# A change to a kernel

A Trainium2 kernel in raw Bass for eight cores. Each change is traced through the code before it is run; then its result is given, and at the end why.

## The inputs

From the reference program:

~~~python
kernel_name = 'mk_seq_postln_d1_jaxref_4096_555321'
def setup_inputs(seed: int = 0):
    np.random.seed(seed)
    _w = jnp.asarray
    def _L0_attn_setup():
        import jax, jax.numpy as jnp
        import numpy as np
        BLOCK_H = 32
        BLOCK_W = 32
        N_FEAT = 4096
        K_FEAT = 4096
        key = jax.random.key(seed)
        k1, k2, k3 = jax.random.split(key, 3)
        data = jax.random.normal(k1, (4, 1024, K_FEAT), dtype=jnp.float32)
        weight = jax.random.normal(k2, (N_FEAT, K_FEAT), dtype=jnp.float32) * 0.02
        nb, kb = (N_FEAT // BLOCK_H, K_FEAT // BLOCK_W)
        block_pattern = jax.random.randint(k3, (nb, kb), 0, 2, dtype=jnp.int32)
        mask = jnp.repeat(jnp.repeat(block_pattern, BLOCK_H, axis=0), BLOCK_W, axis=1)
        return {'data': data, 'weight': weight, 'mask': mask}
    _L0_attn_in = _L0_attn_setup()
    def _L0_ffn_setup():
        import jax, jax.numpy as jnp
        import numpy as np
        OUT, IN = (4096, 4096)
        PACKED = (OUT * IN + 1) // 2
        def _dequant_weight(weight_packed, scale, zero_point):
            low = (weight_packed & 15).astype(jnp.float32)
            high = (weight_packed >> 4 & 15).astype(jnp.float32)
            unpacked = jnp.stack([low, high], axis=1).reshape(-1)
            w = unpacked[:OUT * IN].reshape(OUT, IN)
            return (w - zero_point) * scale
        key = jax.random.key(seed)
        k1, k2, k3, k4, k5 = jax.random.split(key, 5)
        x = jax.random.normal(k1, (4, 2048, IN), dtype=jnp.float32)
        weight_packed = jax.random.randint(k2, (PACKED,), 0, 256, dtype=jnp.int32)
        scale = jax.random.uniform(k3, (OUT, 1), dtype=jnp.float32) * 0.01 + 0.0001
        zero_point = jax.random.uniform(k4, (OUT, 1), dtype=jnp.float32) * 8.0
        bias = jax.random.normal(k5, (OUT,), dtype=jnp.float32) * 0.02
        return {'x': x, 'weight_packed': weight_packed, 'scale': scale, 'zero_point': zero_point, 'bias': bias}
    _L0_ffn_in = _L0_ffn_setup()
    _d = {
        "L0_attn_data": _L0_attn_in["data"],
        "L0_attn_weight": _L0_attn_in["weight"],
        "L0_attn_mask": _L0_attn_in["mask"],
        "L0_ffn_weight_packed": _L0_ffn_in["weight_packed"],
        "L0_ffn_scale": _L0_ffn_in["scale"],
        "L0_ffn_zero_point": _L0_ffn_in["zero_point"],
        "L0_ffn_bias": _L0_ffn_in["bias"],
    }
    _x0 = _d["L0_attn_data"]
    _d["L0_attn_data"] = jax.random.normal(jax.random.fold_in(jax.random.key(seed), 1), (2, 4096, 4096), dtype=_x0.dtype)
    del _x0
    return _d
~~~

## The kernel

This version passes the check below. Parts that the changes do not touch are left out, as marked.

~~~python
import numpy as np
from contextlib import ExitStack
import concourse.bass as bass
import concourse.mybir as mybir
from concourse.bass_utils import run_bass_kernel_spmd
F32 = mybir.dt.float32
BF16 = mybir.dt.bfloat16
I32 = mybir.dt.int32
AF = mybir.ActivationFunctionType
ALU = mybir.AluOpType
AX = mybir.AxisListType
N_CORES = 8
KAPPA = 0.5 ** 0.5
def build_program(D, SC):
    assert D == 4096 and SC == 1024
    C = 32
    HW = 512
    NV0 = 1
    NCG = 8
    NCH = 8
    nc = bass.Bass("TRN2", target_bir_lowering=False,
                   dynamic_dma_scratch_size=1024)
    t_xk = nc.dram_tensor("xk", [NCG, 128, 4 * SC], F32, kind="ExternalInput")
    t_w0 = nc.dram_tensor("w0", [NCG, 128, 512 * NV0], F32, kind="ExternalInput")
    t_w2 = nc.dram_tensor("w2", [8, 128, 1024], F32, kind="ExternalInput")
    t_w1 = nc.dram_tensor("w1", [C - NV0 - 2, 2, 128, 2048], F32, kind="ExternalInput")
    t_mk = nc.dram_tensor("mk", [C, 2, 128, 2048], I32, kind="ExternalInput")
    t_pk = nc.dram_tensor("pk", [NCH, 8, 64, 2048], I32, kind="ExternalInput")
    t_szb = nc.dram_tensor("szb", [NCH, 3 * HW], F32, kind="ExternalInput")
    t_sh = nc.dram_tensor("sh", [128, 1], I32, kind="ExternalInput")
    t_out = nc.dram_tensor("out", [SC, D], F32, kind="ExternalOutput")
    with ExitStack() as st_:
        E = st_.enter_context
        xbuf = E(nc.sbuf_tensor("xbuf", [128, 2 * C * HW], BF16))
        hbuf = E(nc.sbuf_tensor("hbuf", [128, 2 * C * HW], BF16))
        ring = E(nc.sbuf_tensor("ring", [128, 20480], F32))
        acc = E(nc.sbuf_tensor("acc", [128, 3072], F32))
        ones = E(nc.sbuf_tensor("ones", [128, 128], F32))
        invd = E(nc.sbuf_tensor("invd", [128, 1], F32))
        one1 = E(nc.sbuf_tensor("one1", [128, 1], F32))
        epsk = E(nc.sbuf_tensor("epsk", [128, 1], F32))
        bmr = E(nc.sbuf_tensor("bmr", [128, 2 * 2 * C], F32))
        bm = E(nc.sbuf_tensor("bm", [128, 4 * C], F32))
        shs = E(nc.sbuf_tensor("shs", [128, 1], I32))
        epsc = E(nc.sbuf_tensor("epsc", [128, 1], F32))
        mv1 = E(nc.sbuf_tensor("mv1", [128, 16], F32))
        nv1 = E(nc.sbuf_tensor("nv1", [128, 8], F32))
        rr1 = E(nc.sbuf_tensor("rr1", [128, 8], F32))
        esum = E(nc.sbuf_tensor("esum", [128, 8], F32))
        st2 = E(nc.sbuf_tensor("st2", [128, 128], F32))
        red2 = E(nc.sbuf_tensor("red2", [128, 16], F32))
        mv2 = E(nc.sbuf_tensor("mv2", [128, 16], F32))
        nv2 = E(nc.sbuf_tensor("nv2", [128, 8], F32))
        rr2 = E(nc.sbuf_tensor("rr2", [128, 8], F32))
        nm2 = E(nc.sbuf_tensor("nm2", [128, 8], F32))
        ring_bf = ring.bitcast(BF16)
        ring_i = ring.bitcast(I32)
        hst = hbuf.bitcast(F32)
# ... lines 59 to 61 left out
        ps = [E(nc.psum_tensor("ps%d" % i, [128, HW], F32)) for i in range(8)]
        RB_WM, RB_WR, RB_MR = 0, 32768, 57344
        def f32_at(byte, n):
            return ring[:, byte // 4: byte // 4 + n]
        def i32_at(byte, n):
            return ring_i[:, byte // 4: byte // 4 + n]
        def bf_at(byte, n):
            return ring_bf[:, byte // 2: byte // 2 + n]
        def wm_w(v, c):
            o = 4096 * (v % 4) + 128 * c
            return ring_bf[:, o: o + 128]
        def xt(h, c):
            o = C * HW * h + HW * c
            return xbuf[:, o: o + HW]
        def ht(h, v):
            o = C * HW * h + HW * v
            return hbuf[:, o: o + HW]
        def slab(v):
            return bf_at(RB_WR + 1024 * v, HW) if v < 24 else bf_at(1024 * (v - 24), HW)
        def slab4(k):
            return bf_at(RB_WR + 4096 * k, 4 * HW) if k < 6 else bf_at(4096 * (k - 6), 4 * HW)
        def hct(j, n):
            o = 2 * D * (j // 2) + 2 * HW * n + j % 2
            return bass.AP(xbuf, o, [[2 * C * HW, 128], [2, HW]])
        def x2_cols(j, c0, cn):
            o = 2 * D * (j // 2) + 2 * c0 + j % 2
            return bass.AP(xbuf, o, [[2 * C * HW, 128], [2, cn]])
        def h_tok(h, v, j):
            o = C * HW * h + HW * v + 256 * (j // 2) + j % 2
            return bass.AP(hbuf, o, [[2 * C * HW, 128], [2, 128]])
        def acc_tok(o, j):
            return bass.AP(acc, o + 256 * (j // 2) + j % 2, [[3072, 128], [2, 128]])
        def stg_at(k):
            return 24576 // 4 + 1024 * (k % 2)
        def tmp(t):
            return f32_at(8192 + 2048 * t, HW)
        def fout(j, half):
            b = RB_MR if j % 2 == 0 else 16384
            return f32_at(b + 8192 * half, 2048)
        def out_cols(j, c0, cn):
            return bass.AP(t_out, D * (256 * (j // 2) + j % 2) + c0, [[2 * D, 128], [1, cn]])
        def bcrow(n, r):
            o = 1536 * (n % 2) + HW * r
            return acc[:, o: o + HW]
        def acc_s(h):
            return acc[:, HW * h: HW * (h + 1)]
        def acc_q(h):
            return acc[:, SC + HW * h: SC + HW * (h + 1)]
        def acc_e(h):
            o = 2 * D * h + 3584
            return x_f[:, o: o + HW]
        def acc_e_tok(h, j):
            o = 2 * D * h + 3584 + 256 * (j // 2) + j % 2
            return bass.AP(x_f, o, [[C * HW, 128], [2, 128]])
        def sqb(i):
            return acc[:, 2 * SC + HW * (i % 2): 2 * SC + HW * (i % 2 + 1)]
        def ures(n, j):
            return f32_at(16384 + 2048 * (j % 4), HW) if n < NCH - 1 else tmp(2 + j % 2)
        def tslot(n, j):
            return j % 4 if n < NCH - 1 else j % 2
        def junk(t):
            return bf_at(8192 + 2048 * t, HW)
        def idx(v, h):
            if v < C - 4:
                return 2 * v + h
            return 2 * (C - 4) + 4 * h + (v - (C - 4))
        vh = sorted(((v, h) for v in range(C) for h in range(2)), key=lambda a: idx(*a))
        NWC = NCG + 8 + 2 * (C - NV0 - 2)
        def wchunk(v, j):
            return NCG + 4 * (v - NV0) + j if v < NV0 + 2 else NCG + 8 + 2 * (v - NV0 - 2) + j
        ACT_MASKS = (8, 9)
        def nred(i):
            return i + 1 - sum(1 for k in ACT_MASKS if k <= i)
        def w0_at(g):
            return RB_WR + 2048 * (g % 4)
        def w2_at(j):
            return RB_WR + (8192 + 4096 * j) % 24576
        def wslot(v, j):
            return (2 * (v - NV0 - 2) + j + 2) % 3
        def wturn(v, j):
            return (2 * (v - NV0 - 2) + j) // 3
        def bank1(v, h):
            return (2 * v + h) % 8
        BANK2 = (2, 4, 6, 1, 5, 7, 0, 3)
        def sem(name):
            return E(nc.semaphore(name))
# ... lines 148 to 157 left out
        q_out = [sem("q_out%d" % i) for i in range(4)]
        s_cst = sem("s_constants")
        s_az = sem("s_acc_zeroed")
        s_red = sem("s_mask_reduced")
# ... lines 162 to 166 left out
        s_g1 = sem("s_gemm1")
        s_ev = sem("s_h_evicted")
        s_sq = sem("s_h_squared")
        s_as = sem("s_acc_sum")
        s_aq = sem("s_acc_squares")
        s_mb = sem("s_mean_bcast")
        s_st = sem("s_stats_columns")
        s_sc = sem("s_stats_scaled")
        s_nv = sem("s_negvar1")
        s_ln = sem("s_logvar1")
        s_r = sem("s_rstd1")
        s_cen = sem("s_h_centered")
        s_ea = sem("s_acc_centered")
        s_em = sem("s_centered_cols")
        s_es = sem("s_centered_sum")
# ... lines 182 to 184 left out
        s_cast = sem("s_slab_cast")
        s_slab = sem("s_slab_free")
        s_g2 = sem("s_gemm2")
        s_a, s_b, s_c, s_x2 = sem("s_epi_scaled"), sem("s_epi_zero"), sem("s_epi_res"), sem("s_epi_x2")
        s_q2 = sem("s_squares2")
        s_red2, s_mv2, s_nv2 = sem("s_sums2"), sem("s_means2"), sem("s_negvar2")
        s_ln2, s_r2, s_nm2 = sem("s_logvar2"), sem("s_rstd2"), sem("s_shift2")
        s_fa, s_fv = sem("s_final_scalar"), sem("s_final_vector")
        blk = E(nc.Block())
        @blk.sync
        def _(e):
            def load_mask(i):
                if i - 3 in ACT_MASKS:
                    e.wait_ge(s_ra, 2 * (i - 3 - ACT_MASKS[0]) + 2)
                elif i >= 3:
                    e.wait_ge(s_red, nred(i - 3))
                e.dma_start(out=i32_at(RB_MR + 8192 * (i % 3), 2048),
                            in_=t_mk.ap()[i // 2, i % 2]).then_inc(q_m[i % 3], 16)
            def load_x(g):
                if g >= 4:
                    e.wait_ge(s_xc, g - 3)
                if g < NCG - 1:
                    e.dma_start(out=hst[:, 4096 * (g % 4): 4096 * (g % 4 + 1)],
                                in_=t_xk.ap()[g]).then_inc(q_x[g % 4], 16)
                else:
                    for k in range(4):
                        o = 4096 * (g % 4) + 1024 * k
                        e.dma_start(out=hst[:, o: o + 1024],
                                    in_=t_xk.ap()[g][:, 1024 * k: 1024 * (k + 1)]
                                    ).then_inc(q_xl[k], 16)
            def load_w0(g):
                if g >= 4:
                    e.wait_ge(s_wf, g - 3)
                e.dma_start(out=f32_at(w0_at(g), 512), in_=t_w0.ap()[g]).then_inc(q_w0[g % 4], 16)
            def load_w_quarter(j):
                if j >= 4:
                    e.wait_ge(s_wf, (NCG, NCG, NCG + 1, NCG + 2)[j - 4])
                e.dma_start(out=f32_at(w2_at(j), 1024), in_=t_w2.ap()[j]).then_inc(q_w2[j], 16)
            def load_w(v, j):
                i = 2 * (v - NV0 - 2) + j
                s = wslot(v, j)
                e.wait_ge(s_wf, (NCG + 4, NCG + 6, NCG + 8)[i] if i < 3 else NCG + 8 + i - 2)
                e.dma_start(out=f32_at(RB_WR + 8192 * s, 2048),
                            in_=t_w1.ap()[v - NV0 - 2, j]).then_inc(q_w[s], 16)
            def load_rows(n):
                if n < 2:
                    e.wait_ge(s_st, 2)
                    e.wait_ge(s_mb, 2)
                    e.wait_ge(s_aq, 2 * C)
                else:
                    e.wait_ge(s_x2, 8 * (n - 1))
                e.dma_start(out=acc[:, 1536 * (n % 2): 1536 * (n % 2 + 1)],
                            in_=bass.AP(t_szb, 1536 * n, [[0, 128], [1, 1536]])
                            ).then_inc(q_bc[n % 2], 16)
# ... lines 239 to 283 left out
            for j in range(7):
                for half in range(2):
                    e.wait_ge(s_fv if half == 0 else s_fa, j + 1)
                    e.dma_start(out=out_cols(j, 2048 * half, 2048),
                                in_=fout(j, half)).then_inc(q_out[2 * (j % 2) + half], 16)
# ... lines 289 to 292 left out
            for i in range(4):
                e.wait_ge(q_out[i], 64 if i < 2 else 80)
        @blk.gpsimd
        def _(e):
            e.memset(acc[:, 0: 2 * SC], 0.0).then_inc(s_az, 1)
            e.wait_ge(s_az, 1)
            def add_stats(i):
                v, h = vh[i]
                e.wait_ge(s_ev, i + 1)
                if v > 0:
                    e.wait_ge(s_as, idx(v - 1, h) + 1)
                e.tensor_tensor(acc_s(h), acc_s(h), ht(h, v), ALU.add).then_inc(s_as, 1)
                e.wait_ge(s_sq, i + 1)
                if v > 0:
                    e.wait_ge(s_aq, idx(v - 1, h) + 1)
                e.tensor_tensor(acc_q(h), acc_q(h), sqb(i), ALU.add).then_inc(s_aq, 1)
            def add_centered(h, v):
                e.wait_ge(s_cen, C * h + v + 1)
                if v == 1:
                    e.wait_ge(s_g1, 60 + 4 * h)
                    e.tensor_tensor(acc_e(h), ht(h, 0), ht(h, 1), ALU.add).then_inc(s_ea, 1)
                else:
                    e.wait_ge(s_ea, (C - 1) * h + v - 1)
                    e.tensor_tensor(acc_e(h), acc_e(h), ht(h, v), ALU.add).then_inc(s_ea, 1)
            def scale_zero(n):
                e.wait_ge(q_bc[n % 2], 16 * (n // 2 + 1))
                e.tensor_tensor(bcrow(n, 1), bcrow(n, 1), bcrow(n, 0), ALU.mult).then_inc(s_zs, 1)
            for i in range(2 * C - 4):
                add_stats(i)
            cuts = (1, 6, 11, 12, C)
            for t in range(4):
                add_stats(2 * C - 4 + t)
                for v in range(cuts[t], cuts[t + 1]):
                    add_centered(0, v)
            scale_zero(0)
            for v in range(1, C):
                add_centered(1, v)
            for n in range(1, NCH):
                scale_zero(n)
        @blk.vector
        def _(e):
            def reduce_mask(i):
                e.wait_ge(q_m[i % 3], 16 * (i // 3 + 1))
                src = i32_at(RB_MR + 8192 * (i % 3), 2048).rearrange("p (b n) -> p b n", b=2)
                e.tensor_reduce(bmr[:, 2 * i: 2 * i + 2], src, AX.X, ALU.add).then_inc(s_red, 1)
                e.wait_ge(s_red, nred(i))
                e.tensor_scalar(bm[:, 2 * i: 2 * i + 2], bmr[:, 2 * i: 2 * i + 2],
                                0.0, None, ALU.is_gt).then_inc(s_bm, 1)
            def block_mask(i):
                e.wait_ge(s_ra, 2 * (i - ACT_MASKS[0]) + 2)
                e.tensor_scalar(bm[:, 2 * i: 2 * i + 2], bmr[:, 2 * i: 2 * i + 2],
                                0.0, None, ALU.is_gt).then_inc(s_bm, 1)
            def cast_x(g):
                e.wait_ge(q_x[g % 4], 16 * (g // 4 + 1))
                dst = bass.AP(xbuf, 4 * g * HW,
                              [[2 * C * HW, 128], [HW, 4], [C * HW, 2], [1, HW]])
                src = hst[:, 4096 * (g % 4): 4096 * (g % 4 + 1)].rearrange(
                    "p (c h s) -> p c h s", h=2, s=HW)
                e.tensor_copy(dst, src).then_inc(s_xc, 1)
            def cast_x_last(k):
                e.wait_ge(q_xl[k], 16)
                dst = bass.AP(xbuf, (4 * (NCG - 1) + k) * HW,
                              [[2 * C * HW, 128], [C * HW, 2], [1, HW]])
                o = 4096 * ((NCG - 1) % 4) + 1024 * k
                src = hst[:, o: o + 1024].rearrange("p (h s) -> p h s", s=HW)
                e.tensor_copy(dst, src).then_inc(s_xc, 1)
            def regroup_x(h, q):
                e.wait_ge(s_xc, NCG + 3)
                o = C * HW // 2 * h + 64 * q
                pat = [[C * HW, 128], [1, 64], [HW // 2, C]]
                e.transpose(bass.AP(h_i, o, pat), bass.AP(x_i, o, pat)).then_inc(s_rt, 1)
            def evict(i):
                v, h = vh[i]
                e.wait_ge(s_g1, i + 1)
                e.wait_ge(s_rt, 4 * h + 4)
                e.tensor_tensor(ht(h, v), ps[bank1(v, h)][:, 0:HW], ht(h, v),
                                ALU.add).then_inc(s_ev, 1)
            def unpack(n, k):
                i = 8 * n + k
                e.wait_ge(q_pk[i % 3], 16 * (i // 3 + 1))
                t = i32_at(RB_MR + 8192 * (i % 3), 2048)
                e.tensor_scalar(t, t, shs[:, 0:1], 15, ALU.logical_shift_right,
                                ALU.bitwise_and).then_inc(s_un, 1)
            def center(h, v):
                e.wait_ge(s_mb, h + 1)
                m = ps[3 * h][:, 0:HW]
                if v == 0:
                    e.wait_ge(s_as, 60 + 4 * h)
                    e.wait_ge(s_sq, 60 + 4 * h)
                e.scalar_tensor_tensor(ht(h, v), ht(h, v), KAPPA, m, ALU.mult,
                                       ALU.subtract).then_inc(s_cen, 1)
            def turn_h(n, h):
                k = 2 * n + h
                e.wait_ge(s_cen, C * h + 4 * n + 4)
                if k < 2:
                    e.wait_ge(s_g1, 2 * C)
                else:
                    e.wait_ge(q_tr[k - 2], 256)
                e.transpose(bass.AP(ring_i, stg_at(k), [[20480, 128], [32, 4], [128, 8], [1, 32]]),
                            bass.AP(h_i, C * HW // 2 * h + HW // 2 * 4 * n,
                                    [[C * HW, 128], [256, 4], [32, 8], [1, 32]])
                            ).then_inc(s_tp, 1)
            def stats1(h):
                b = ps[2] if h == 0 else ps[5]
                e.wait_ge(s_st, h + 1)
                e.tensor_copy(mv1[:, 8 * h: 8 * h + 8], b[:, 0:8]).then_inc(s_sc, 1)
                e.wait_ge(s_sc, 3 * h + 1)
                e.tensor_tensor(nv1[:, 4 * h: 4 * h + 4], mv1[:, 8 * h: 8 * h + 4],
                                mv1[:, 8 * h: 8 * h + 4], ALU.mult).then_inc(s_sc, 1)
                e.wait_ge(s_sc, 3 * h + 2)
                e.tensor_tensor(nv1[:, 4 * h: 4 * h + 4], nv1[:, 4 * h: 4 * h + 4],
                                mv1[:, 8 * h + 4: 8 * h + 8], ALU.subtract).then_inc(s_sc, 1)
            def centered_sum(h):
                e.wait_ge(s_em, h + 1)
                b = ps[BANK2[4 * h]]
                e.tensor_copy(esum[:, 4 * h: 4 * h + 4], b[:, 0:4]).then_inc(s_es, 1)
            def epi_scale(n, j):
                i = 8 * n + j
                e.wait_ge(s_g2, i + 1)
                e.wait_ge(q_bc[n % 2], 16 * (n // 2 + 1))
                e.wait_ge(s_r, j // 4 + 1)
                if n == NCH - 1:
                    e.wait_ge(s_q2, 8 * n if j < 2 else i - 1)
                elif i >= 4:
                    e.wait_ge(s_q2, i - 3)
                e.scalar_tensor_tensor(tmp(tslot(n, j)), ps[BANK2[j]][:, 0:HW], rr1[:, j: j + 1],
                                       bcrow(n, 0), ALU.mult, ALU.mult).then_inc(s_a, 1)
            def epi_zero(n, j):
                i = 8 * n + j
                if n == NCH - 1 and j < 2:
                    e.wait_ge(s_q2, 8 * n)
                elif n == NCH - 1:
                    e.wait_ge(s_x2, i - 1)
                elif i >= 4:
                    e.wait_ge(s_x2, i - 3)
                e.wait_ge(s_es, j // 4 + 1)
                e.wait_ge(s_zs, n + 1)
                e.wait_ge(q_tr[2 * n + j // 4], 256)
                e.scalar_tensor_tensor(ures(n, j), bcrow(n, 1), esum[:, j: j + 1], hct(j, n),
                                       ALU.mult, ALU.subtract, reverse1=True).then_inc(s_b, 1)
            def epi_res(n, j):
                e.wait_ge(s_b, 8 * n + j + 1)
                e.wait_ge(s_r, j // 4 + 1)
                e.scalar_tensor_tensor(ures(n, j), ures(n, j), rr1[:, j: j + 1], bcrow(n, 2),
                                       ALU.mult, ALU.add).then_inc(s_c, 1)
            def epi_x2(n, j):
                e.wait_ge(s_a, 8 * n + j + 1)
                e.wait_ge(s_c, 8 * n + j + 1)
                e.scalar_tensor_tensor(hct(j, n), tmp(tslot(n, j)), 1.0, ures(n, j),
                                       ALU.mult, ALU.add,
                                       accum_out=st2[:, 16 * j + n: 16 * j + n + 1]
                                       ).then_inc(s_x2, 1)
            def scale_group(n, g):
                for j in range(4 * g, 4 * g + 4):
                    epi_scale(n, j)
            def residual_group(n, g):
                for j in range(4 * g, 4 * g + 4):
                    epi_zero(n, j)
                for j in range(4 * g, 4 * g + 4):
                    epi_res(n, j)
            def x2_group(n, g):
                for j in range(4 * g, 4 * g + 4):
                    epi_x2(n, j)
            def stats2(j):
                e.wait_ge(s_q2, 8 * 7 + j + 1)
                e.wait_ge(s_x2, 8 * 7 + j + 1)
                e.tensor_reduce(red2[:, 2 * j: 2 * j + 2],
                                st2[:, 16 * j: 16 * j + 16].rearrange("p (k n) -> p k n", k=2),
                                AX.X, ALU.add).then_inc(s_red2, 1)
                e.wait_ge(s_red2, j + 1)
                e.tensor_scalar(mv2[:, 2 * j: 2 * j + 2], red2[:, 2 * j: 2 * j + 2],
                                -1.0 / D, None, ALU.mult).then_inc(s_mv2, 1)
                e.wait_ge(s_mv2, j + 1)
                e.scalar_tensor_tensor(nv2[:, j: j + 1], mv2[:, 2 * j: 2 * j + 1],
                                       mv2[:, 2 * j: 2 * j + 1], mv2[:, 2 * j + 1: 2 * j + 2],
                                       ALU.mult, ALU.add).then_inc(s_nv2, 1)
            def finish_cols(j, c0, cn):
                e.wait_ge(s_r2, j + 1)
                if j == 0:
                    e.wait_ge(s_cast, 64)
                if j >= 2:
                    e.wait_ge(q_out[2 * (j % 2)], 16 * (j // 2))
                e.tensor_scalar(fout(j, 0)[:, c0: c0 + cn], x2_cols(j, c0, cn),
                                mv2[:, 2 * j: 2 * j + 1], rr2[:, j: j + 1],
                                ALU.add, ALU.mult).then_inc(s_fv, 1)
            e.memset(ones[:], KAPPA / D).then_inc(s_cst, 1)
            e.memset(invd[:], 1.0 / D).then_inc(s_cst, 1)
            e.memset(one1[:], 1.0).then_inc(s_cst, 1)
            e.memset(epsk[:], 1e-5 * KAPPA * KAPPA).then_inc(s_cst, 1)
            e.memset(epsc[:], 1e-5).then_inc(s_cst, 1)
            for i in range(2 * NV0):
                reduce_mask(i)
            for g in range(NCG):
                if g == NCG - 1:
                    reduce_mask(2)
                    reduce_mask(3)
                    for k in range(4):
                        cast_x_last(k)
                else:
                    cast_x(g)
            regroup_x(0, 0)
# ... lines 494 to 537 left out
            evict(61)
            unpack(0, 6)
            unpack(0, 7)
            for v in range(9, 18):
                center(0, v)
            evict(62)
            stats1(0)
            for v in range(18, 27):
                center(0, v)
            evict(63)
            for v in range(27, C):
                center(0, v)
            for v in range(C):
                if v == 16:
                    stats1(1)
                center(1, v)
            turn_h(0, 0)
            turn_h(0, 1)
            for n in range(NCH - 1):
                if n > 0:
                    scale_group(n - 1, 1)
# ... lines 559 to 580 left out
                unpack(n + 1, 5)
                unpack(n + 1, 6)
                unpack(n + 1, 7)
            n = NCH - 1
            scale_group(n - 1, 1)
            x2_group(n - 1, 1)
            epi_zero(n, 0)
            epi_res(n, 0)
            for j in range(8):
                epi_scale(n, j)
                epi_x2(n, j)
                if j < 7:
                    epi_zero(n, j + 1)
                stats2(j)
                if j < 7:
                    epi_res(n, j + 1)
# ... lines 597 to 600 left out
        def _(e):
            def mask_w0(cg):
                e.wait_ge(q_w0[cg % 4], 16 * (cg // 4 + 1))
                e.wait_ge(s_bm, 2)
                for b in range(4):
                    src = f32_at(w0_at(cg) + 512 * b, 128).rearrange("p (c n) -> p c n", n=32)
                    dst = bass.AP(ring_bf, 512 * cg + 32 * b, [[40960, 128], [128, 4], [1, 32]])
                    i = e.mul(dst, src, bm[:, b: b + 1])
                i.then_inc(s_wf, 1)
            def mask_quarter(j):
                v = 1 + j // 4
                e.wait_ge(s_bm, 2 * v + 2)
                e.wait_ge(q_w2[j], 16)
                for b in range(4):
                    src = f32_at(w2_at(j) + 1024 * b, 256).rearrange("p (c n) -> p c n", n=32)
                    dst = bass.AP(ring_bf, 4096 + 1024 * j + 32 * b, [[40960, 128], [128, 8], [1, 32]])
                    i = e.mul(dst, src, bm[:, 4 * v + b: 4 * v + b + 1])
                i.then_inc(s_wf, 1)
# ... lines 619 to 632 left out
            def sum_mask(i):
                e.wait_ge(q_m[i % 3], 16 * (i // 3 + 1))
                for b in range(2):
                    o = RB_MR + 8192 * (i % 3) + 4096 * b
                    e.activation(f32_at(o, 1024), i32_at(o, 1024), AF.Copy,
                                 accum_out=bmr[:, 2 * i + b: 2 * i + b + 1]).then_inc(s_ra, 1)
            def square(i):
                v, h = vh[i]
                e.wait_ge(s_ev, i + 1)
                if i >= 2:
                    e.wait_ge(s_aq, i - 1)
                e.activation(sqb(i), ht(h, v), AF.Square).then_inc(s_sq, 1)
            def load_packed(i):
                if i < 3:
                    e.wait_ge(s_red, nred(2 * C - 1))
                else:
                    e.wait_ge(s_cast, i - 2)
                e.dma_start(out=i32_at(RB_MR + 8192 * (i % 3), 2048),
                            in_=bass.AP(t_pk, i * 64 * 2048,
                                        [[2048, 64], [0, 2], [1, 2048]])
                            ).then_inc(q_pk[i % 3], 16)
            def cast(n, k):
                i = 8 * n + k
                e.wait_ge(s_un, i + 1)
                if n == 0:
                    e.wait_ge(s_wf, NWC)
                    if k >= 6:
                        e.wait_ge(s_g1, 61)
                elif k < 7:
                    e.wait_ge(s_slab, 7 * (n - 1) + k + 1)
                else:
                    e.wait_ge(s_g2, 8 * n)
                e.copy(slab4(k), i32_at(RB_MR + 8192 * (i % 3), 2048)).then_inc(s_cast, 1)
                if i + 3 < 8 * NCH:
                    load_packed(i + 3)
            def rstd1(h):
                e.wait_ge(s_sc, 3 * h + 3)
                e.activation(nv1[:, 4 * h: 4 * h + 4], nv1[:, 4 * h: 4 * h + 4], AF.Ln,
                             bias=epsk[:], scale=-KAPPA * KAPPA).then_inc(s_ln, 1)
                e.wait_ge(s_ln, h + 1)
                e.activation(rr1[:, 4 * h: 4 * h + 4], nv1[:, 4 * h: 4 * h + 4], AF.Exp,
                             scale=-0.5).then_inc(s_r, 1)
            def square2(n, j):
                e.wait_ge(s_x2, 8 * n + j + 1)
                e.activation(junk(tslot(n, j)), hct(j, n), AF.Square,
                             accum_out=st2[:, 16 * j + 8 + n: 16 * j + 9 + n]).then_inc(s_q2, 1)
            e.wait_ge(s_cst, 5)
            for cg in range(NCG):
                mask_w0(cg)
            for j in range(8):
                mask_quarter(j)
            mask_w(3)
            sum_mask(8)
            sum_mask(9)
            mask_w(4)
            for u in range(C - 5):
                square(2 * u)
                square(2 * u + 1)
                if u + 5 < C:
                    mask_w(u + 5)
            for i in range(3):
                load_packed(i)
            square(54)
            square(55)
            square(56)
            square(57)
            cast(0, 0)
            square(58)
            cast(0, 1)
            cast(0, 2)
            square(59)
            for k in range(3, 6):
                cast(0, k)
            square(60)
            square(61)
            cast(0, 6)
            cast(0, 7)
            square(62)
            rstd1(0)
            square(63)
            rstd1(1)
            for n in range(NCH - 1):
                if n > 0:
                    for t in range(4):
                        square2(n - 1, 4 + t)
                for k in range(5):
# ... lines 719 to 721 left out
                for k in range(5, 8):
                    cast(n + 1, k)
            for t in range(4):
                square2(NCH - 2, 4 + t)
            def rstd2(j):
                e.wait_ge(s_nv2, j + 1)
                e.activation(nv2[:, j: j + 1], nv2[:, j: j + 1], AF.Ln,
                             bias=epsc[:], scale=-1.0).then_inc(s_ln2, 1)
                e.wait_ge(s_ln2, j + 1)
                e.activation(rr2[:, j: j + 1], nv2[:, j: j + 1], AF.Exp,
                             scale=-0.5).then_inc(s_r2, 1)
                e.wait_ge(s_r2, j + 1)
                e.mul(nm2[:, j: j + 1], rr2[:, j: j + 1],
                      mv2[:, 2 * j: 2 * j + 1]).then_inc(s_nm2, 1)
            def finish_half(j, c0, cn):
                e.wait_ge(s_nm2, j + 1)
                if j == 1:
                    e.wait_ge(q_tr[14], 256)
                    e.wait_ge(q_tr[15], 256)
                if j >= 2:
                    e.wait_ge(q_out[2 * (j % 2) + 1], 16 * (j // 2))
                e.activation(fout(j, 1)[:, c0: c0 + cn], x2_cols(j, 2048 + c0, cn), AF.Identity,
                             bias=nm2[:, j: j + 1], scale=rr2[:, j: j + 1]).then_inc(s_fa, 1)
            for j in range(8):
                square2(NCH - 1, j)
# ... lines 747 to 756 left out
        def _(e):
            def g1(v, c, h):
                i = e.matmul(ps[bank1(v, h)][:, 0:HW], wm_w(v, c), xt(h, c),
                             start=(c == 0), stop=(c == C - 1), skip_group_check=True)
                if c == C - 1:
                    i.then_inc(s_g1, 1)
            def run1(v, h):
                if v >= 4:
                    e.wait_ge(s_ev, idx(v - 4, h) + 1)
                for c in range(C):
                    if h == 0:
                        nc_ = 8 if v < NV0 + 2 else 16
                        if c % nc_ == 0:
                            e.wait_ge(s_wf, wchunk(v, c // nc_) + 1)
                    g1(v, c, h)
            def mean_bcast(h):
                e.wait_ge(s_as, 60 + 4 * h)
                e.matmul(ps[3 * h][:, 0:HW], ones[:], acc_s(h), start=True, stop=True,
                         skip_group_check=True).then_inc(s_mb, 1)
            def stat_cols(h):
                b = ps[2] if h == 0 else ps[5]
                e.wait_ge(s_aq, 60 + 4 * h)
                for k in range(2):
                    for j in range(4):
                        i = e.matmul(b[:, 4 * k + j: 4 * k + j + 1],
                                     acc_tok(SC * k + HW * h, j),
                                     invd[:, 0:1], start=True, stop=True,
                                     skip_group_check=True)
                i.then_inc(s_st, 1)
            def sum_cols(h):
                b = ps[BANK2[4 * h]]
                e.wait_ge(s_ea, (C - 1) * (h + 1))
                e.wait_ge(s_a, 4 * h + 1)
                for j in range(4):
                    i = e.matmul(b[:, j: j + 1], acc_e_tok(h, j),
                                 one1[:], start=True, stop=True, skip_group_check=True)
                i.then_inc(s_em, 1)
            def g2(n, j, v):
                h = j // 4
                i = e.matmul(ps[BANK2[j]][:, 0:HW], h_tok(h, v, j % 4), slab(v),
                             start=(v == 0), stop=(v == C - 1), skip_group_check=True)
                if v == C - 1:
                    i.then_inc(s_g2, 1)
                return i
            def keep_busy(n):
                for t in range(n):
                    e.matmul(ps[7][:, 0:HW], wm_w(0, t % 24), xt(t % 2, t % 24),
                             start=True, stop=True, skip_group_check=True)
            e.wait_ge(s_cst, 5)
            for cg in range(NCG):
                if cg == NCG - 1:
                    keep_busy(16)
                e.wait_ge(s_xc, cg + 1)
                e.wait_ge(s_wf, cg + 1)
                if cg < NCG - 1:
                    for c in range(4 * cg, 4 * cg + 4):
                        for v in range(NV0):
                            for h in range(2):
                                g1(v, c, h)
                else:
                    for c in range(4 * cg, 4 * cg + 4):
                        e.wait_ge(s_xc, NCG + c % 4)
                        for h in range(2):
                            g1(0, c, h)
                        if c < C - 1:
                            keep_busy(5)
            for i in range(2 * NV0, 61):
                run1(*vh[i])
            mean_bcast(0)
            run1(*vh[61])
            stat_cols(0)
            run1(*vh[62])
            run1(*vh[63])
            for n in range(NCH - 1):
                for g in range(2):
                    for v in range(C):
                        if g == 0 and v % 4 == 0:
                            e.wait_ge(s_cast, 8 * n + v // 4 + 1)
                        if n == 0:
                            e.wait_ge(s_cen, C * g + v + 1)
                        for t in range(4):
                            j = 4 * g + t
                            if v == 0:
                                if n > 0:
                                    e.wait_ge(s_a, 8 * (n - 1) + j + 1)
                                    if n == 1 and t == 0:
                                        e.wait_ge(s_es, g + 1)
                                elif g == 0:
                                    e.wait_ge(s_sc, 1)
                                    e.wait_ge(s_ev, 61)
                                else:
                                    e.wait_ge(s_sc, 4)
                                    e.wait_ge(s_ev, 64)
                                    if t == 3:
                                        e.wait_ge(s_cen, 2 * C)
                            i = g2(n, j, v)
                        if g == 1 and v % 4 == 3 and v < C - 1:
                            i.then_inc(s_slab, 1)
                        if n == 0 and g == 0 and v == 5:
                            mean_bcast(1)
                        if n == 0 and g == 0 and v == 9:
                            stat_cols(1)
                        if n == 0 and g == 1 and v == 8:
                            sum_cols(0)
                        if n == 1 and g == 0 and v == 30:
                            sum_cols(1)
            n = NCH - 1
            for j in range(8):
                e.wait_ge(s_a, 8 * (n - 1) + j + 1)
                for v in range(C):
                    if j == 0 and v % 4 == 0:
                        e.wait_ge(s_cast, 8 * n + v // 4 + 1)
                    g2(n, j, v)
    return nc
def host_prepare(D, SC, x, W, mask, packed, scale, zp, bias, n_cores):
    C = 32
# ... lines 873 to 886 left out
    szb = np.ascontiguousarray(
        np.stack([scale.reshape(-1), zp.reshape(-1), bias.reshape(-1)]).reshape(3, 8, 4, 4, 32).transpose(1, 0, 3, 2, 4)
    ).reshape(8, 1536).astype(np.float32, copy=False)
    sh = np.ascontiguousarray(((np.arange(128) % 2) * 4).astype(np.int32).reshape(128, 1))
    shared = dict(w0=w0, w2=w2, w1=w1, mk=mk, pk=pk, szb=szb, sh=sh)
    in_maps = []
    for cix in range(n_cores):
        xT = x[SC * cix: SC * (cix + 1)].T
        m = dict(shared)
        m["xk"] = np.ascontiguousarray(
            xT.reshape(128, 8, 4, SC)[kbp].transpose(1, 0, 2, 3)).reshape(8, 128, 4 * SC)
        in_maps.append(m)
    return in_maps
def kernel(L0_attn_data, L0_attn_weight, L0_attn_mask, L0_ffn_weight_packed,
           L0_ffn_scale, L0_ffn_zero_point, L0_ffn_bias):
    D = L0_attn_weight.shape[0]
    B, S, _ = L0_attn_data.shape
    SC = B * S // N_CORES
    x = np.ascontiguousarray(np.asarray(L0_attn_data, dtype=np.float32).reshape(B * S, D))
    in_maps = host_prepare(
        D, SC, x, np.asarray(L0_attn_weight, np.float32),
        np.asarray(L0_attn_mask), np.asarray(L0_ffn_weight_packed, np.int32),
        np.asarray(L0_ffn_scale, np.float32), np.asarray(L0_ffn_zero_point, np.float32),
# ... lines 910 to 916 left out
~~~

## The check

Each version is built for the chip and then run in the instruction-level simulator with its race detector on. The run must end, and the outputs must be finite and agree with the reference within bounds. A version can fail by a data race, a semaphore race, a deadlock, NaN or inf, wrong values, a read of memory that it has not written, or a refusal by the build. The simulator fills memory that was never written with NaN and refuses most reads of bytes that still belong to an earlier tile. The race detector takes semaphore waits and drains, with what follows from them, as order. Queue order serves between TensorE's matmuls and transposes, except in the row-tile case below; on another engine it does not order a compute instruction's write after an earlier compute instruction's read, whatever the distance. It also counts as data races, when nothing orders them, two engines on one PSUM bank and 32-partition quadrant, reads included; two matmuls from different row tiles of one tiling mode into one bank and quadrant; and two Pool instructions in which different Q7 cores both read or both write the same 16 partitions, the cores being counted from each operand's start partition. A wait on an engine's compute instruction covers its earlier compute instructions. Most reads of SBUF or PSUM bytes last written under another tensor's name are refused, padding included.

## Change 1, to the kernel above

~~~diff
--- before.py
+++ after.py
@@ -42,13 +42,13 @@
         bmr = E(nc.sbuf_tensor("bmr", [128, 2 * 2 * C], F32))
         bm = E(nc.sbuf_tensor("bm", [128, 4 * C], F32))
         shs = E(nc.sbuf_tensor("shs", [128, 1], I32))
-        epsc = E(nc.sbuf_tensor("epsc", [128, 1], F32))
-        mv1 = E(nc.sbuf_tensor("mv1", [128, 16], F32))
         nv1 = E(nc.sbuf_tensor("nv1", [128, 8], F32))
         rr1 = E(nc.sbuf_tensor("rr1", [128, 8], F32))
         esum = E(nc.sbuf_tensor("esum", [128, 8], F32))
         st2 = E(nc.sbuf_tensor("st2", [128, 128], F32))
         red2 = E(nc.sbuf_tensor("red2", [128, 16], F32))
+        mvp = E(nc.sbuf_tensor("mvp", [128, 16], F32))
+        eps7 = E(nc.sbuf_tensor("eps7", [128, 8], F32))
         mv2 = E(nc.sbuf_tensor("mv2", [128, 16], F32))
         nv2 = E(nc.sbuf_tensor("nv2", [128, 8], F32))
         rr2 = E(nc.sbuf_tensor("rr2", [128, 8], F32))
@@ -171,8 +171,9 @@
         s_aq = sem("s_acc_squares")
         s_mb = sem("s_mean_bcast")
         s_st = sem("s_stats_columns")
-        s_sc = sem("s_stats_scaled")
-        s_nv = sem("s_negvar1")
+        s_mc = sem("s_mean_copied")
+        s_ms = sem("s_mean_squared")
+        s_va = sem("s_acc_variance")
         s_ln = sem("s_logvar1")
         s_r = sem("s_rstd1")
         s_cen = sem("s_h_centered")
@@ -188,6 +189,7 @@
         s_a, s_b, s_c, s_x2 = sem("s_epi_scaled"), sem("s_epi_zero"), sem("s_epi_res"), sem("s_epi_x2")
         s_q2 = sem("s_squares2")
         s_red2, s_mv2, s_nv2 = sem("s_sums2"), sem("s_means2"), sem("s_negvar2")
+        s_mvp, s_e7 = sem("s_means2_partial"), sem("s_eps_squares2")
         s_ln2, s_r2, s_nm2 = sem("s_logvar2"), sem("s_rstd2"), sem("s_shift2")
         s_fa, s_fv = sem("s_final_scalar"), sem("s_final_vector")
         blk = E(nc.Block())
@@ -306,6 +308,10 @@
                 if v > 0:
                     e.wait_ge(s_aq, idx(v - 1, h) + 1)
                 e.tensor_tensor(acc_q(h), acc_q(h), sqb(i), ALU.add).then_inc(s_aq, 1)
+            def take_mean_square(h):
+                e.wait_ge(s_ms, h + 1)
+                e.wait_ge(s_aq, 60 + 4 * h)
+                e.tensor_tensor(acc_q(h), acc_q(h), acc_s(h), ALU.subtract).then_inc(s_va, 1)
             def add_centered(h, v):
                 e.wait_ge(s_cen, C * h + v + 1)
                 if v == 1:
@@ -322,8 +328,12 @@
             cuts = (1, 6, 11, 12, C)
             for t in range(4):
                 add_stats(2 * C - 4 + t)
+                if t == 1:
+                    take_mean_square(0)
                 for v in range(cuts[t], cuts[t + 1]):
                     add_centered(0, v)
+                    if v == 20:
+                        take_mean_square(1)
             scale_zero(0)
             for v in range(1, C):
                 add_centered(1, v)
@@ -392,16 +402,10 @@
                             bass.AP(h_i, C * HW // 2 * h + HW // 2 * 4 * n,
                                     [[C * HW, 128], [256, 4], [32, 8], [1, 32]])
                             ).then_inc(s_tp, 1)
-            def stats1(h):
-                b = ps[2] if h == 0 else ps[5]
-                e.wait_ge(s_st, h + 1)
-                e.tensor_copy(mv1[:, 8 * h: 8 * h + 8], b[:, 0:8]).then_inc(s_sc, 1)
-                e.wait_ge(s_sc, 3 * h + 1)
-                e.tensor_tensor(nv1[:, 4 * h: 4 * h + 4], mv1[:, 8 * h: 8 * h + 4],
-                                mv1[:, 8 * h: 8 * h + 4], ALU.mult).then_inc(s_sc, 1)
-                e.wait_ge(s_sc, 3 * h + 2)
-                e.tensor_tensor(nv1[:, 4 * h: 4 * h + 4], nv1[:, 4 * h: 4 * h + 4],
-                                mv1[:, 8 * h + 4: 8 * h + 8], ALU.subtract).then_inc(s_sc, 1)
+            def copy_mean(h):
+                e.wait_ge(s_mb, h + 1)
+                e.tensor_scalar(acc_s(h), ps[3 * h][:, 0:HW], 1.0 / KAPPA, None,
+                                ALU.mult).then_inc(s_mc, 1)
             def centered_sum(h):
                 e.wait_ge(s_em, h + 1)
                 b = ps[BANK2[4 * h]]
@@ -453,19 +457,29 @@
             def x2_group(n, g):
                 for j in range(4 * g, 4 * g + 4):
                     epi_x2(n, j)
-            def stats2(j):
-                e.wait_ge(s_q2, 8 * 7 + j + 1)
-                e.wait_ge(s_x2, 8 * 7 + j + 1)
+            def partial2(j):
+                e.wait_ge(s_q2, 8 * 6 + j + 1)
+                e.wait_ge(s_x2, 8 * 6 + j + 1)
                 e.tensor_reduce(red2[:, 2 * j: 2 * j + 2],
-                                st2[:, 16 * j: 16 * j + 16].rearrange("p (k n) -> p k n", k=2),
+                                st2[:, 16 * j: 16 * j + 16].rearrange(
+                                    "p (k n) -> p k n", k=2)[:, :, 0: 7],
                                 AX.X, ALU.add).then_inc(s_red2, 1)
                 e.wait_ge(s_red2, j + 1)
-                e.tensor_scalar(mv2[:, 2 * j: 2 * j + 2], red2[:, 2 * j: 2 * j + 2],
-                                -1.0 / D, None, ALU.mult).then_inc(s_mv2, 1)
+                e.tensor_scalar(mvp[:, 2 * j: 2 * j + 2], red2[:, 2 * j: 2 * j + 2],
+                                -1.0 / D, None, ALU.mult).then_inc(s_mvp, 1)
+                e.wait_ge(s_mvp, j + 1)
+                e.tensor_scalar(eps7[:, j: j + 1], mvp[:, 2 * j + 1: 2 * j + 2],
+                                -1.0, 1e-5, ALU.mult, ALU.add).then_inc(s_e7, 1)
+            def stats2(j):
+                e.wait_ge(s_x2, 8 * 7 + j + 1)
+                e.wait_ge(s_e7, j + 1)
+                e.tensor_scalar(mv2[:, 2 * j: 2 * j + 1], st2[:, 16 * j + 7: 16 * j + 8],
+                                -1.0 / D, mvp[:, 2 * j: 2 * j + 1],
+                                ALU.mult, ALU.add).then_inc(s_mv2, 1)
                 e.wait_ge(s_mv2, j + 1)
                 e.scalar_tensor_tensor(nv2[:, j: j + 1], mv2[:, 2 * j: 2 * j + 1],
-                                       mv2[:, 2 * j: 2 * j + 1], mv2[:, 2 * j + 1: 2 * j + 2],
-                                       ALU.mult, ALU.add).then_inc(s_nv2, 1)
+                                       mv2[:, 2 * j: 2 * j + 1], eps7[:, j: j + 1],
+                                       ALU.mult, ALU.subtract, reverse1=True).then_inc(s_nv2, 1)
             def finish_cols(j, c0, cn):
                 e.wait_ge(s_r2, j + 1)
                 if j == 0:
@@ -479,7 +493,6 @@
             e.memset(invd[:], 1.0 / D).then_inc(s_cst, 1)
             e.memset(one1[:], 1.0).then_inc(s_cst, 1)
             e.memset(epsk[:], 1e-5 * KAPPA * KAPPA).then_inc(s_cst, 1)
-            e.memset(epsc[:], 1e-5).then_inc(s_cst, 1)
             for i in range(2 * NV0):
                 reduce_mask(i)
             for g in range(NCG):
@@ -541,15 +554,15 @@
             for v in range(9, 18):
                 center(0, v)
             evict(62)
-            stats1(0)
+            copy_mean(0)
             for v in range(18, 27):
                 center(0, v)
             evict(63)
             for v in range(27, C):
                 center(0, v)
             for v in range(C):
-                if v == 16:
-                    stats1(1)
+                if v == 2:
+                    copy_mean(1)
                 center(1, v)
             turn_h(0, 0)
             turn_h(0, 1)
@@ -584,6 +597,8 @@
             n = NCH - 1
             scale_group(n - 1, 1)
             x2_group(n - 1, 1)
+            for j in range(8):
+                partial2(j)
             epi_zero(n, 0)
             epi_res(n, 0)
             for j in range(8):
@@ -666,17 +681,21 @@
                 if i + 3 < 8 * NCH:
                     load_packed(i + 3)
             def rstd1(h):
-                e.wait_ge(s_sc, 3 * h + 3)
-                e.activation(nv1[:, 4 * h: 4 * h + 4], nv1[:, 4 * h: 4 * h + 4], AF.Ln,
-                             bias=epsk[:], scale=-KAPPA * KAPPA).then_inc(s_ln, 1)
+                e.wait_ge(s_st, h + 1)
+                e.activation(nv1[:, 4 * h: 4 * h + 4], ps[5][:, 4 * h: 4 * h + 4], AF.Ln,
+                             bias=epsk[:], scale=KAPPA * KAPPA).then_inc(s_ln, 1)
                 e.wait_ge(s_ln, h + 1)
                 e.activation(rr1[:, 4 * h: 4 * h + 4], nv1[:, 4 * h: 4 * h + 4], AF.Exp,
                              scale=-0.5).then_inc(s_r, 1)
+            def square_mean(h):
+                e.wait_ge(s_mc, h + 1)
+                e.activation(acc_s(h), acc_s(h), AF.Square,
+                             scale=(D / 128.0) ** 0.5).then_inc(s_ms, 1)
             def square2(n, j):
                 e.wait_ge(s_x2, 8 * n + j + 1)
                 e.activation(junk(tslot(n, j)), hct(j, n), AF.Square,
                              accum_out=st2[:, 16 * j + 8 + n: 16 * j + 9 + n]).then_inc(s_q2, 1)
-            e.wait_ge(s_cst, 5)
+            e.wait_ge(s_cst, 4)
             for cg in range(NCG):
                 mask_w0(cg)
             for j in range(8):
@@ -708,8 +727,10 @@
             cast(0, 6)
             cast(0, 7)
             square(62)
+            square(63)
+            square_mean(0)
+            square_mean(1)
             rstd1(0)
-            square(63)
             rstd1(1)
             for n in range(NCH - 1):
                 if n > 0:
@@ -725,10 +746,11 @@
                 square2(NCH - 2, 4 + t)
             def rstd2(j):
                 e.wait_ge(s_nv2, j + 1)
-                e.activation(nv2[:, j: j + 1], nv2[:, j: j + 1], AF.Ln,
-                             bias=epsc[:], scale=-1.0).then_inc(s_ln2, 1)
+                e.wait_ge(s_q2, 8 * 7 + j + 1)
+                e.activation(rr2[:, j: j + 1], st2[:, 16 * j + 15: 16 * j + 16], AF.Ln,
+                             bias=nv2[:, j: j + 1], scale=1.0 / D).then_inc(s_ln2, 1)
                 e.wait_ge(s_ln2, j + 1)
-                e.activation(rr2[:, j: j + 1], nv2[:, j: j + 1], AF.Exp,
+                e.activation(rr2[:, j: j + 1], rr2[:, j: j + 1], AF.Exp,
                              scale=-0.5).then_inc(s_r2, 1)
                 e.wait_ge(s_r2, j + 1)
                 e.mul(nm2[:, j: j + 1], rr2[:, j: j + 1],
@@ -774,14 +796,13 @@
                 e.matmul(ps[3 * h][:, 0:HW], ones[:], acc_s(h), start=True, stop=True,
                          skip_group_check=True).then_inc(s_mb, 1)
             def stat_cols(h):
-                b = ps[2] if h == 0 else ps[5]
-                e.wait_ge(s_aq, 60 + 4 * h)
-                for k in range(2):
-                    for j in range(4):
-                        i = e.matmul(b[:, 4 * k + j: 4 * k + j + 1],
-                                     acc_tok(SC * k + HW * h, j),
-                                     invd[:, 0:1], start=True, stop=True,
-                                     skip_group_check=True)
+                e.wait_ge(s_va, h + 1)
+                e.wait_ge(s_ev, 63)
+                for j in range(4):
+                    i = e.matmul(ps[5][:, 4 * h + j: 4 * h + j + 1],
+                                 acc_tok(SC + HW * h, j),
+                                 invd[:, 0:1], start=True, stop=True,
+                                 skip_group_check=True)
                 i.then_inc(s_st, 1)
             def sum_cols(h):
                 b = ps[BANK2[4 * h]]
@@ -802,7 +823,7 @@
                 for t in range(n):
                     e.matmul(ps[7][:, 0:HW], wm_w(0, t % 24), xt(t % 2, t % 24),
                              start=True, stop=True, skip_group_check=True)
-            e.wait_ge(s_cst, 5)
+            e.wait_ge(s_cst, 4)
             for cg in range(NCG):
                 if cg == NCG - 1:
                     keep_busy(16)
@@ -824,7 +845,6 @@
                 run1(*vh[i])
             mean_bcast(0)
             run1(*vh[61])
-            stat_cols(0)
             run1(*vh[62])
             run1(*vh[63])
             for n in range(NCH - 1):
@@ -842,10 +862,9 @@
                                     if n == 1 and t == 0:
                                         e.wait_ge(s_es, g + 1)
                                 elif g == 0:
-                                    e.wait_ge(s_sc, 1)
                                     e.wait_ge(s_ev, 61)
                                 else:
-                                    e.wait_ge(s_sc, 4)
+                                    e.wait_ge(s_ln, 2)
                                     e.wait_ge(s_ev, 64)
                                     if t == 3:
                                         e.wait_ge(s_cen, 2 * C)
@@ -854,7 +873,9 @@
                             i.then_inc(s_slab, 1)
                         if n == 0 and g == 0 and v == 5:
                             mean_bcast(1)
-                        if n == 0 and g == 0 and v == 9:
+                        if n == 0 and g == 0 and v == 12:
+                            stat_cols(0)
+                        if n == 0 and g == 0 and v == 24:
                             stat_cols(1)
                         if n == 0 and g == 1 and v == 8:
                             sum_cols(0)
~~~

### Trace

1. The hunks, in order.
- Tensors: `epsc`, `mv1` removed; `mvp` [128,16], `eps7` [128,8] added, F32.
- Semaphores: `s_sc`, `s_nv` removed; `s_mc`, `s_ms`, `s_va`, `s_mvp`, `s_e7` added.
- Pool: `take_mean_square(h)`, acc_q minus acc_s, placed at t == 1 and after add_centered(0, 20).
- Vector: `stats1` becomes `copy_mean` (bank 3h into acc_s); `partial2` added; `stats2` rewritten; memset of `epsc` removed; copy_mean(1) at v == 2.
- Scalar: `rstd1` reads `ps[5]`; `square_mean` added; `rstd2` reads st2 with bias nv2; s_cst threshold 4; order of square(63), rstd1 changed.
- TensorE: `stat_cols` makes 4 columns in `ps[5]` for each h, moved into the n = 0 loop at v 12 and 24; waits on s_sc replaced.

2. Space. Removed 4 + 64 bytes, added 64 + 32: growth of 28 bytes by declared sizes. Total: xbuf 65536, hbuf 65536, ring 81920, acc 12288 = 225280; ones 512 = 225792; invd, one1, epsk 12; bmr 512; bm 512; shs 4; nv1, rr1, esum 96; st2 512; red2, mvp 128; eps7 32; mv2 64; nv2, rr2, nm2 96. Sum 1968 gives 227760. The partition has 229376 active bytes and the scratch is set to 1024: about 228,200 are left for the tensors, a margin of about 400. If tensors were padded to 32 bytes, invd, one1, epsk and shs add 28 each = 112: 227872, still below. Lines 59 to 61 are left out (x_f, x_i, h_i look like views). It fits.

3. s_cst. Memsets in the printed code: ones, invd, one1, epsk = 4 increments. Waits for 4 on Scalar and TensorE. The threshold matches, and every constant is covered. `epsc` has no printed reader after the change.

4. Indices. idx(v,h) for v ≥ 28 is 56 + 4h + (v-28). So h = 0 ends at i = 59 and h = 1 at 63. `s_as >= 60 + 4h` means all of that half. In Pool, add_stats(60) is t = 0, add_stats(61) t = 1, 62, 63.

5. take_mean_square(0), after add_stats(61). It waits s_ms ≥ 1, which comes from square_mean(0) on Scalar, placed after square(63). Does square(63) depend on Pool work after add_stats(61)? square(63) waits s_ev ≥ 64 and `s_aq >= 62`. s_aq 62 comes from add_stats(61), before the new stall. square(62) needs s_aq 61. evict(63) on Vector waits s_g1 ≥ 64. So square(63) can go. square_mean(0) waits s_mc ≥ 1: copy_mean(0) sits after evict(62), and waits s_mb ≥ 1. Scalar's earlier cast(0,6), cast(0,7) wait s_g1 61 and s_un 8; unpack(0,6) and (0,7) are after evict(61), before center 9 on. No loop there.

6. Does Vector need Pool? evict(63) has no s_aq wait. center(0, v) waits s_mb, and at v = 0 s_as and s_sq ≥ 60. copy_mean(0) overwrites acc_s(0): the reader is mean_bcast(0), whose end s_mb covers; the Pool writers are covered through mean_bcast's s_as ≥ 60. Pool does not read acc_s(0) afterwards until take_mean_square.

7. Does center(0,0) on Vector now need a Pool step behind the stall? s_as ≥ 60 is add_stats(59). Good. Center for h = 1 at v = 0 waits s_as ≥ 64 and s_sq ≥ 64: s_as 64 needs add_stats(63), on Pool after take_mean_square(0) and add_centered(0, 1..11).
add_centered(0,v) waits s_cen ≥ v + 1, from the h = 0 centers, and at v = 1 `s_g1 >= 60`. The h = 0 centers all precede center(1,0) on Vector. Good.

8. copy_mean(1) comes before center(1,2), waits s_mb ≥ 2: mean_bcast(1) on TensorE at n = 0, g = 0, v = 5, which waits s_as ≥ 64. TensorE at v = 5 needs s_cast 2, s_cen 6. Does TensorE stall on Pool's later work? stat_cols(0) at v = 12 waits s_va ≥ 1: take_mean_square(0), which needs s_ms 1, s_aq 60. It comes after mean_bcast(1). Pool reaches add_stats(63) after add_stats(62), whose s_sq ≥ 63, 64 come from square(62), square(63); these precede square_mean. No cycle.

9. square_mean(1) waits s_mc ≥ 2, requiring copy_mean(1), mean_bcast(1), add_stats(63). Before it Scalar has issued everything add_stats(63) needs, square_mean(0) included. add_stats(63) needs take_mean_square(0) done and add_centered(0,11), cuts[2] = 11: t = 2 runs 62 then v = 11, t = 3 runs 63 then v = 12 onwards. Scalar then stalls until s_mc 2. It holds load_packed and cast(1,·) only later; cast(0,7) is already done. rstd1(0) waits s_st ≥ 1.

10. take_mean_square(1), after add_centered(0,20): needs s_ms 2 from square_mean(1), then s_aq 64. add_centered(0,20) needs center(0,20), done. No wait on later Pool. stat_cols(1) at v = 24 waits s_va ≥ 2. g2 for n = 0 at v = 12..24 needs s_cen v + 1 and s_cast ≥ 7 at v = 24: cast(0,6), issued earlier. Good.

11. rstd1(1) waits s_st 2 and increments s_ln; TensorE at g = 1 waits `s_ln >= 2`. rstd1(1)'s Ln precedes; no cycle. Epilogue: scale_group(0,0) waits s_r, later.

12. Banks. BANK2 = (2,4,6,1,5,7,0,3). g = 0 of n = 0 uses banks 2, 4, 6, 1. Means use 0 (h = 0) and 3. Stats use 5. Bank 5 in gemm 1: bank1(v,h) = (2v+h)%8 = 5 for h = 1, v ≡ 2 mod 4; the last is v = 30, idx(30,1) = 62, so evict(62) gives s_ev 63. `stat_cols` waits `s_ev >= 63`. Good. Bank 3: h = 1, v ≡ 1: v = 29, i = 61.

13. mean_bcast(0) writes bank 0 before run1(vh[61]): bank 0 is h = 0, v = 28, i = 56; readers evict(56). Does mean_bcast wait s_as ≥ 60, which follows s_ev 60. Yes. mean_bcast(1) into bank 3: s_as 64 follows s_ev 64.

14. g = 0 previously waited s_sc 1 because stats used bank 2. Now bank 2 is h = 0, v = 29, i = 57; 4 is i = 58 (v = 30); 6 is v = 31, i = 59; bank 1 is h = 1, v = 28, i = 60. s_ev ≥ 61 covers all four. Good.

15. g = 1 uses 5, 7, 0, 3. Bank 5's stats readers: rstd1's Ln on Scalar, s_ln 2 covers both. Does rstd1(0)'s Ln on bank 5 collide with stat_cols(1)'s matmuls on bank 5? stat_cols(0) raises s_st 1 at v = 12; rstd1(0) then reads ps[5][:, 0:4]. stat_cols(1) writes ps[5][:, 4:8] at v = 24. Same bank, all quadrants. Is there an order from Ln(0) to stat_cols(1)? stat_cols(1) waits s_va 2, s_ev 63. s_va 2 follows s_ms 2, from square_mean(1). Scalar issues square_mean(0), square_mean(1), rstd1(0). rstd1(0) comes after square_mean(1), so s_ms 2 does not cover it.

16. Other orders to TensorE before v = 24: s_cast ≥ 7 at v = 24 (cast(0,6), before rstd1), s_cen ≤ 25, no s_ln or s_r. Does center or copy_mean on Vector depend on rstd1? Centers do not. Pool's path between: add_stats and add_centered, whose waits do not rest on rstd1. So nothing orders Ln(0) before stat_cols(1).

17. The other way: could Ln(0) be held until after stat_cols(1)? It waits only `s_st >= 1`, which stat_cols(0) satisfies. So the read of bank 5 by Scalar and the write by TensorE are unordered in both directions.18. The remaining places, briefly. Numbers: bank 3h holds KAPPA·mean, copy_mean gives mean, Square with scale √32 gives 32·mean², and 128 partitions times 1/D give mean². Ln takes KAPPA²·var + epsk: right.
partial2 sums n = 0..6; mvp is negative, so eps7 = partial + 1e-5. stats2 uses `reverse1=True`: eps7 - mean², and rstd2 adds st2 column 15 over D. Consistent. partial2(j) waits s_q2 ≥ 48 + j + 1, from square2(6, j), issued before; no cycle. rstd2 waits s_q2 ≥ 56 + j + 1 for column 15.

19. load_rows(0), (1) overwrite acc. They wait s_st 2 (stat_cols read acc_q), s_mb 2, s_aq 64; take_mean_square precedes s_st. These remain ordered.

20. Weighing: the deadlock questions of steps 5 to 11 close, the values agree, and space fits. The fault is step 15's: Scalar's Ln in rstd1(0) reads bank 5 while TensorE's stat_cols(1) may write the same bank in the same quadrants, with no wait between. The Trainium skill's PSUM page says two engines on one bank and quadrant collide even at disjoint columns, so the separate columns 0:4 and 4:8 do not help. The missing order holds on every schedule, even if the two do not coincide in time. The forecast is a data race on bank 5; the doubt is whether the detector reports an unordered pair that does not overlap in time.

Verdict before the run: it fails with a data race (chance of passing: 13 in 100).

### Result

The version failed with a data race.

~~~text
PsumBankConflict: PSUM bank conflict (core 0): PE WRITE(ps5) and the earlier Activation READ(ps5) both use PSUM bank 5, partitions 0-31, and nothing orders them: the earlier instruction is Activation instruction #386 and engine PE is only synchronized with Activation instructions through #385.
Prior Instruction I-3887 : ACT Activation out=[dt.float32@nv1_set:[[8, 128], [1, 4]]] in=[dt.float32@ps5_set:[[512, 128], [1, 4]], dt.float32@epsk_set:[[1, 128], [1, 1]], 0.5000000000000001, 0] func=ActivationFunctionType.Ln  update:S[s_logvar1]++1
Current Instruction I-6755 :  PE Matmult out=[dt.float32@ps5_set+4:[[512, 128], [1, 1]]] in=[dt.float32@invd_set:[[1, 128], [1, 1]], dt.float32@acc_set+1536:[[3072, 128], [2, 128]]] start_tensor_calc=True stop_tensor_calc=True tile_size=(128, 128) tile_position=(0, 0) 
~~~

## Trying a fix

Step 15 found this: Activation #386 is `rstd1(0)`'s Ln, reading `ps5` columns 0:4, and I-6755 is `stat_cols(1)`'s first matmul, at column 4. PE's waits reach only #385. The second `stat_cols` must wait for `s_ln` 1, which keeps both halves in bank 5.

~~~diff
--- before.py
+++ after.py
@@ -799,4 +799,6 @@
                 e.wait_ge(s_va, h + 1)
                 e.wait_ge(s_ev, 63)
+                if h == 1:
+                    e.wait_ge(s_ln, 1)
                 for j in range(4):
                     i = e.matmul(ps[5][:, 4 * h + j: 4 * h + j + 1],
~~~

The Ln that raises `s_ln` to 1 has finished its read before `stat_cols(1)` writes. It needs `s_st` 1 from v == 12 and `square_mean(1)`, which rests on `mean_bcast(1)` at v == 5; both precede v == 24 on TensorE, so no cycle forms. Later users of bank 5 wait for `s_ln` 2. No tensor or semaphore is added. The left-out lines and a fault hidden behind the first remain the doubt. Chance of passing: 88 in 100.

The patched version passed the check.

The run confirms that `stat_cols(1)` is now ordered after `rstd1(0)`'s Ln, and that no deadlock or second fault shows; the patched version was not run on a chip. The patch cures the fault and gives up the overlap of that Ln with the second matmuls. "The second `stat_cols` must wait for `s_ln` 1" is too strong: making `rstd1(0)` wait for `s_st` 2 would also order the pair, and separate banks would leave no conflict to order.

## Why change 1 failed

The rule is the one that the check states and that the Trainium skill's PSUM page gives: two engines on one bank and 32-partition quadrant conflict when nothing orders their accesses, reads included, and the page adds that disjoint columns do not help. Before the change the halves lay in `ps[2]` and `ps[5]`, so the reader of the first never shared a bank with the second's matmuls.

On a chip the skill page gives a collision error and wrong read data if the accesses coincide. Whether they would coincide here is not run.

The trace in hindsight. The forecast was right, by the right cause. Steps 15 and 16 decided it, and both hold: the first finds the missing order, the second closes the other routes. On step 20's doubt, the message gives the missing order as its ground and names no overlap in time. Steps 5 to 11 found no deadlock and step 2 found room; the failing version was built and reached this conflict, and the patched version passed with the same tensors. Step 2 rested partly on left-out lines 59 to 61, guessed to be views. The trace named no second fault, and the patched version's run showed none.

To carry over. When two results are moved into one PSUM bank and quadrant, check that each engine's accesses to one are ordered against the other engines' accesses to the other, in either direction, since disjoint columns do not separate two engines.
